# A change to a kernel

A Trainium2 kernel in Tile. Each change is traced through the code before it is run; then its result is given, and at the end why.

## The inputs

From the reference program:

~~~python
kernel_name = 'mk_xattn_seq_d1_seqx_r2_879c67'
_drawn_inputs = setup_inputs
def setup_inputs(seed: int=0):
    np.random.seed(seed)
    _w = jnp.asarray
    def _rec_inputs():
        import jax
        import jax.numpy as jnp
        _rk = jax.random.key(seed)
        x = 7.22e-05 + 1 * jax.random.normal(jax.random.fold_in(_rk, 1), (32, 256, 1024), jnp.float32)
        _lenS = 256 - jax.random.randint(jax.random.fold_in(_rk, 7), (32,), 0, max(1, 256 // 4) + 1, jnp.int32)
        _lenS2 = 256 - jax.random.randint(jax.random.fold_in(_rk, 8), (32,), 0, max(1, 256 // 4) + 1, jnp.int32)
        _ctx_2048P = jax.random.normal(jax.random.fold_in(_rk, 11), (32, 16, 1024), jnp.float32)
        _ctx_2048c = jax.random.dirichlet(jax.random.fold_in(_rk, 511), 0.3 * jnp.ones((16,), jnp.float32), (32, 256))
        _ctx_2048t = jnp.einsum('bsk,bkd->bsd', _ctx_2048c, _ctx_2048P)
        _ctx_2048t = _ctx_2048t * jax.lax.rsqrt(jnp.mean(jnp.square(_ctx_2048t)) + 1e-12) * 0.953939
        ctx_2048 = 4.13588e-05 + 0.999923 * (_ctx_2048t + 0.3 * jax.random.normal(jax.random.fold_in(_rk, 611), (32, 256, 1024), jnp.float32))
        return (x, ctx_2048)
    x, ctx_2048 = _rec_inputs()
    def _L0_xattn_setup():
        import jax, jax.numpy as jnp
        import numpy as np
        B, C, N = (8, 256, 1024)
        key = jax.random.key(seed)
        ks = jax.random.split(key, 7)
        s = 1.0 / np.sqrt(C)
        return {'x': jax.random.normal(ks[0], (B, C, N), dtype=jnp.float32), 'y': jax.random.normal(ks[1], (B, C, N), dtype=jnp.float32), 'w_qk': jax.random.normal(ks[2], (C, C), dtype=jnp.float32) * s, 'w_v': jax.random.normal(ks[3], (C, C), dtype=jnp.float32) * s, 'b_v': jax.random.normal(ks[4], (C,), dtype=jnp.float32) * s, 'w_t': jax.random.normal(ks[5], (C, C), dtype=jnp.float32) * s, 'b_t': jax.random.normal(ks[6], (C,), dtype=jnp.float32) * s}
    _L0_xattn_all = _L0_xattn_setup()
    _L0_xattn_in = {k: v for k, v in _L0_xattn_all.items() if k in ('w_qk', 'w_v', 'b_v', 'w_t', 'b_t')}
    del _L0_xattn_all
    return {'x': x, 'ctx_2048': ctx_2048, 'L0_xattn_w_qk': _L0_xattn_in['w_qk'], 'L0_xattn_w_v': _L0_xattn_in['w_v'], 'L0_xattn_b_v': _L0_xattn_in['b_v'], 'L0_xattn_w_t': _L0_xattn_in['w_t'], 'L0_xattn_b_t': _L0_xattn_in['b_t']}
def setup_inputs(seed=0):
    import zlib
    import numpy as np
    out = dict(_drawn_inputs(seed))
    spreads = {}
    factors = {}
    for name, (base, spread) in spreads.items():
        noise = np.random.default_rng([zlib.crc32(name.encode()), seed]).standard_normal(out[name].shape)
        drawn = base * np.exp(spread * noise) if base else spread * noise
        out[name] = jnp.asarray(drawn.astype(out[name].dtype))
    for name, factor in factors.items():
        out[name] = (out[name] * factor).astype(out[name].dtype)
    return out
~~~

## The kernel

This version passes the check below.

~~~python
from contextlib import ExitStack, nullcontext
import concourse.bass as bass
import concourse.tile as tile
from concourse import mybir
from concourse.bass import ts
from concourse.masks import make_identity
from concourse._compat import with_exitstack
F32 = mybir.dt.float32
F32R = mybir.dt.float32r
AF = mybir.ActivationFunctionType
ALU = mybir.AluOpType
AX = mybir.AxisListType
class Plan:
    SEEN = 0.06
    class Op:
        pass
    def __init__(self):
        self.ops, self.writer, self.readers = [], {}, {}
    def add(self, engine, busy, lag, reads, writes, trace, port=0.0, early=0.0):
        op = Plan.Op()
        op.at, op.engine, op.busy, op.lag, op.port, op.trace = len(self.ops), engine, busy, lag, port, trace
        op.early = early
        op.needs = {}
        def need(other):
            if other is not None and other is not op and not (other.engine == engine == "pe"):
                op.needs[other.at] = other
        for r in reads:
            need(self.writer.get(r))
            if r.startswith("bank"):
                for other in self.readers.get(r, ()):
                    if other.engine != engine:
                        need(other)
        for w in writes:
            need(self.writer.get(w))
            for other in self.readers.get(w, ()):
                need(other)
        for r in reads:
            self.readers.setdefault(r, []).append(op)
        for w in writes:
            self.writer[w] = op
            self.readers[w] = []
        self.ops.append(op)
    def order(self):
        ops = self.ops
        behind, before, last = {}, {}, None
        for op in ops:
            op.feeds = []
        for op in ops:
            for other in op.needs.values():
                other.feeds.append(op)
            if op.engine == "pe":
                if last is not None:
                    behind[last.at], before[op.at] = op, last
                last = op
        for op in reversed(ops):
            due = [f.due - op.busy - op.lag - self.SEEN for f in op.feeds]
            if op.at in behind:
                due.append(behind[op.at].due - op.busy)
            op.due = min(due, default=0.0) - op.early
        left = [len(op.needs) + (op.at in before) for op in ops]
        can = [0.0] * len(ops)
        free, ready, held, out = {}, {}, 0.0, []
        for op in ops:
            free.setdefault(op.engine, 0.0)
            if not left[op.at]:
                ready.setdefault(op.engine, []).append(op)
        while len(out) < len(ops):
            start, engine = min(
                (max(free[e], min(can[op.at] for op in some)), e) for e, some in ready.items() if some
            )
            within = start + self.LOOK
            op = min((o for o in ready[engine] if can[o.at] <= within), key=lambda o: (o.due, o.at))
            ready[engine].remove(op)
            t = max(free[engine], can[op.at])
            busy, done = op.busy, op.busy + op.lag
            if engine == "dve" and op.port and held > t:
                done = held - t + op.port
                busy, held = done, t + done
                free["pool"] = max(free["pool"], held)
            if engine == "pool" and op.port:
                held = t + op.port
            op.start = t
            free[engine] = t + busy
            out.append(op)
            nexts = [(f, t + done + self.SEEN) for f in op.feeds]
            if op.at in behind:
                nexts.append((behind[op.at], t + busy))
            for f, when in nexts:
                can[f.at] = max(can[f.at], when)
                left[f.at] -= 1
                if not left[f.at]:
                    ready.setdefault(f.engine, []).append(f)
        self.span = max(op.start + op.busy + op.lag for op in ops)
        return out
    def emit(self):
        best = None
        for look in (0.0, 0.15, 0.3):
            self.LOOK = look
            out = self.order()
            if best is None or self.span < best[0]:
                best = self.span, out
        self.span, out = best
        for op in out:
            op.trace()
SET_UP = (
    "G x0 x1 fH00 fH10 fH01 fH11 T fR00 fR10 fR01 fR11 Q fL00 fL10 fL01 fL11 y b"
)
FIRST = (
    "V0 V1^ E0 E1 W0^ W1^ E2 X A0 E3 A1 E4 A2 E5 A3 E6 A4 E7 A5 Y2 A6 k1 S Y3 A7 k0 v0 O"
)
STEADY = (
    "V1^ E0 E1 W0^ W1^ E2 X A0 E3 A1 E4 A2 E5 A3 E6 A4 E7 A5 Y2 A6 k1 S Y3 A7 k0 v0 O"
)
LAST = (
    "V1^ E0 E1 E2 A0 E3 A1 E4 A2 E5 A3 E6 A4 R E7 A5 A6 S a0 a1 D0 D1 F0 F1"
)
@with_exitstack
def kernel_body(
    ctx: ExitStack,
    tc: tile.TileContext,
    x: bass.AP,
    y: bass.AP,
    w_qk: bass.AP,
    w_v: bass.AP,
    b_v: bass.AP,
    w_t: bass.AP,
    b_t: bass.AP,
    out: bass.AP,
):
    nc = tc.nc
    B, C, N = x.shape
    P = 128
    KC = C // P
    NT = N // P
    MB = 512
    MH = N // MB
    HT = NT // 2
    EPS = 1e-7
    G32 = 32
    NG = P // G32
    NB = N // G32
    UP = 4096.0
    FORMS = 3
    HIGH, LOW, REST = range(FORMS)
    ORDER = (HIGH, REST, LOW)
    NY = 2
    NE = 3
    const = ctx.enter_context(tc.tile_pool(name="const", bufs=1))
    ps_m = ctx.enter_context(tc.tile_pool(name="ps_m", bufs=1, space=bass.MemoryType.PSUM))
    one = ctx.enter_context(tc.tile_pool(name="one", bufs=1))
    class InOrder:
        def __init__(self, engine):
            self.engine = engine
            self.last = None
        def __getattr__(self, name):
            def call(*args, **kwargs):
                behind = nullcontext() if self.last is None else tc.issue_after(self.last.ins)
                with behind:
                    self.last = getattr(self.engine, name)(*args, **kwargs)
                return self.last
            return call
    pe, dve, act, pool, sync = (InOrder(g) for g in (nc.tensor, nc.vector, nc.scalar, nc.gpsimd, nc.sync))
    plan = Plan()
    def on_pe(count, columns, reads, writes, trace):
        plan.add("pe", count * max(columns / 2400 + 1 / 75, 1 / 9), 0.163, reads, writes, trace)
    def on_act(columns, reads, writes, trace, more=0.0):
        plan.add("act", columns / 1200 + 0.1 + more, 0.09, reads, writes, trace)
    def on_dve(columns, reads, writes, trace):
        plan.add("dve", columns / 960 + 0.16, 0.0, reads, writes, trace)
    def dve_in_sbuf(columns, reads, writes, trace):
        busy = columns / 960 + 0.07
        plan.add("dve", busy, 0.0, reads, writes, trace, port=busy)
    def dve_small(busy, reads, writes, trace):
        plan.add("dve", busy, 0.0, reads, writes, trace)
    def on_pool(columns, reads, writes, trace):
        busy = columns * 2.25 / 1024 + 0.12
        plan.add("pool", busy, 0.0, reads, writes, trace, port=busy)
    def by_sync(landing, reads, writes, trace):
        plan.add("sync", 0.4, landing, reads, writes, trace)
    def by_act(landing, reads, writes, trace):
        plan.add("act", 0.4, landing, reads, writes, trace)
    def by_pool(landing, reads, writes, trace):
        plan.add("pool", 1.2, landing, reads, writes, trace)
    def value(v):
        return v.bitcast(F32)
    def flat(p):
        return p.rearrange("p h m -> p (h m)")
    def accumulate(into, from_):
        pool.dma_start(into, from_, accum_op=ALU.add)
    few = const.tile([P, P], F32, name="few")
    parts = const.tile([P, NB, NG + 1], F32, name="parts")
    sc = const.tile([P, NB, 1], F32, name="sc")
    ubias = const.tile([P, KC, 1], F32, name="ubias")
    xbias = const.tile([P, KC, 1], F32, name="xbias")
    gw, vw, tw = (const.tile([P, FORMS, KC, C], F32R, name=name) for name in ("gw", "vw", "tw"))
    xf = one.tile([P, FORMS, KC, N], F32R, name="xf")
    gf = one.tile([P, FORMS, KC, N], F32R, name="gf")
    uf = [one.tile([P, FORMS, HT * C], F32R, name=f"uf{q}") for q in range(MH)]
    yf = [one.tile([P, FORMS, KC, MB], F32R, name=f"yf{i}") for i in range(NY)]
    ef = [one.tile([P, FORMS, N], F32R, name=f"ef{i}") for i in range(NE)]
    xr = one.tile([P, KC, N], F32, name="xr")
    yr = [one.tile([P, KC, MB], F32, name=f"yr{i}") for i in range(NY)]
    xo = one.tile([P, KC, N], F32, name="xo")
    xe = one.tile([P, KC, N], F32, name="xe")
    z = one.tile([P, KC, N], F32, name="z")
    acc = one.tile([P, N], F32, name="acc")
    rc = one.tile([P, N], F32, name="rc")
    small = one.tile([P, 3, NT, 1], F32, name="small")
    wtb = one.tile([P, KC], F32, name="wtb")
    nbias = one.tile([P, KC, 1], F32, name="nbias")
    banks = ps_m.tile([P, 8, MB], F32, name="banks")
    def pair(j):
        return banks[:, 2 * j : 2 * j + 2]
    def in_pair(j):
        return [f"bank{2 * j}", f"bank{2 * j + 1}"]
    def matmul(into, lhs, rhs, start, stop):
        pe.matmul(into, lhs, rhs, start=start, stop=stop, skip_group_check=True)
    turn = [0, 1]
    def next_pair():
        j = turn.pop(0)
        turn.append(j)
        return j
    def load_y(q, direct=False):
        b, half = divmod(q, MH)
        s = q % NY
        f, r = yf[s], yr[s]
        name = {j: f"yf{s}{j}" for j in ORDER}
        from_ = y[b].rearrange("(k p) n -> p k n", p=P)[:, :, ts(half, MB)]
        by_sync(7.0, [], [f"yr{s}"], lambda: sync.dma_start(r, from_))
        on_act(N, [f"yr{s}"], [name[HIGH]], lambda: act.copy(f[:, HIGH], r))
        if direct:
            on_pool(
                N, [f"yr{s}", name[HIGH]], [name[REST]],
                lambda: pool.tensor_tensor(f[:, REST], r, value(f[:, HIGH]), ALU.subtract),
            )
        else:
            on_act(N, [name[HIGH]], [name[REST]], lambda: act.mul(f[:, REST], value(f[:, HIGH]), -1.0))
            by_pool(9.0, [name[REST]], [name[REST]], lambda: accumulate(f[:, REST], from_))
        on_act(N, [name[HIGH]], [name[LOW]], lambda: act.mul(f[:, LOW], value(f[:, HIGH]), 1.0 / UP))
        if direct:
            on_pool(
                N, [name[LOW], name[REST]], [name[LOW]],
                lambda: pool.tensor_tensor(f[:, LOW], value(f[:, LOW]), value(f[:, REST]), ALU.add),
            )
        else:
            by_pool(
                8.0, [name[LOW], name[REST]], [name[LOW]],
                lambda: accumulate(value(f[:, LOW]), value(f[:, REST])),
            )
    def x_names(j, k, halves=range(MH)):
        return [f"xf{j}{k}{h}" for h in halves]
    def load_x(b):
        for k in range(KC):
            def of(k=k):
                raw = [f"xr{k}{h}" for h in range(MH)]
                by_sync(6.0, [], raw, lambda: sync.dma_start(xr[:, k], x[b, ts(k, P)]))
                on_act(N, raw, x_names(HIGH, k), lambda: act.copy(xf[:, HIGH, k], xr[:, k]))
                on_pool(
                    N, raw + x_names(HIGH, k), x_names(REST, k),
                    lambda: pool.tensor_tensor(xf[:, REST, k], xr[:, k], value(xf[:, HIGH, k]), ALU.subtract),
                )
                on_act(
                    N, x_names(HIGH, k), x_names(LOW, k),
                    lambda: act.mul(xf[:, LOW, k], value(xf[:, HIGH, k]), 1.0 / UP),
                )
                by_pool(
                    9.0, x_names(LOW, k) + x_names(REST, k), x_names(LOW, k),
                    lambda: accumulate(value(xf[:, LOW, k]), value(xf[:, REST, k])),
                )
            of()
    def channels(j_pair, w, w_name, i, first=True, j_order=ORDER):
        both = pair(j_pair)
        for h in range(MH):
            for j in j_order:
                def of(h=h, j=j):
                    for k in range(KC):
                        matmul(
                            both[:, h], w[:, j, k, ts(i, P)], xf[:, j, k, ts(h, MB)],
                            first and j == j_order[0] and k == 0, j == j_order[-1] and k == KC - 1,
                        )
                on_pe(
                    KC, MB, [f"{w_name}{j}{k}" for k in range(KC)] + [f"xf{j}{k}{h}" for k in range(KC)],
                    [in_pair(j_pair)[h]], of,
                )
    def right(j_pair, forms, names):
        p, at = flat(pair(j_pair)), in_pair(j_pair)
        on_act(N, at, names[0], lambda: act.mul(forms[0], p, 1.0 / UP))
        on_dve(
            N, at + names[0], names[1],
            lambda: dve.scalar_tensor_tensor(forms[1], value(forms[0]), -UP, p, ALU.mult, ALU.add),
        )
        on_dve(
            N, at + names[1], names[2],
            lambda: dve.scalar_tensor_tensor(forms[2], p, 1.0 / UP, value(forms[1]), ALU.mult, ALU.subtract),
        )
    def key_forms(j_pair, i):
        right(j_pair, [gf[:, j, i] for j in range(FORMS)], [[f"gf{j}{i}"] for j in range(FORMS)])
    def keys(b, i):
        j = next_pair()
        channels(j, gw, "gw", i)
        key_forms(j, i)
    def values(b, q, j_pair):
        p = pair(j_pair)
        for t in range(HT):
            for j in ORDER:
                def of(t=t, j=j):
                    for k in range(KC):
                        matmul(
                            p[:, t // 2, ts(t % 2, C)], xf[:, j, k, ts(q * HT + t, P)], vw[:, j, k],
                            t % 2 == 0 and j == ORDER[0] and k == 0, j == ORDER[-1] and k == KC - 1,
                        )
                on_pe(
                    KC, C, [f"vw{j}"] + [f"xf{j}{k}{q}" for k in range(KC)], [in_pair(j_pair)[t // 2]], of
                )
        right(j_pair, [uf[q][:, j] for j in range(FORMS)], [[f"uf{q}{j}"] for j in range(FORMS)])
    def straight(b, c, j_pair):
        channels(j_pair, tw, "tw", c)
        p = flat(pair(j_pair))
        on_act(
            N, in_pair(j_pair) + ["bias"], [f"xe{c}"],
            lambda: act.activation(xe[:, c], p, AF.Identity, bias=xbias[:, c], scale=1.0),
        )
    def energy(b, n):
        jp = next_pair()
        s, e = (b * MH + n // HT) % NY, n % NE
        both, at, f = pair(jp), in_pair(jp), ef[n % NE]
        for h in range(MH):
            for j in ORDER:
                def of(h=h, j=j):
                    for k in range(KC):
                        matmul(
                            both[:, h], yf[s][:, j, k, ts(n % HT, P)], gf[:, j, k, ts(h, MB)],
                            j == ORDER[0] and k == 0, j == ORDER[-1] and k == KC - 1,
                        )
                on_pe(KC, MB, [f"yf{s}{j}"] + [f"gf{j}{k}" for k in range(KC)], [at[h]], of)
        p = flat(both)
        low, rs, ri = (small[:, i, n] for i in range(3))
        nm = {i: f"small{i}{n}" for i in range(3)}
        names = {j: [f"ef{e}{j}{h}" for h in range(MH)] for j in ORDER}
        on_dve(N, at, [nm[0]], lambda: dve.tensor_reduce(low, p, AX.X, ALU.min))
        on_act(
            N, at + [nm[0]], at + [nm[1]],
            lambda: act.activation(p, p, AF.Exp, bias=low, scale=-1.0, accum_out=rs), more=0.193,
        )
        dve_small(0.18, [nm[1]], [nm[2]], lambda: dve.reciprocal(ri, rs))
        def halves(h):
            ph, to, a = both[:, h], f[:, :, ts(h, MB)], acc[:, ts(h, MB)]
            high, rest = names[HIGH][h], names[REST][h]
            on_act(MB, [at[h], nm[2]], [high], lambda: act.mul(to[:, HIGH], ph, ri))
            on_dve(
                MB, [at[h], nm[2], high], [rest],
                lambda: dve.scalar_tensor_tensor(
                    to[:, REST], ph, ri, value(to[:, HIGH]), ALU.mult, ALU.subtract
                ),
            )
            if n == 0:
                on_dve(MB, [at[h], nm[2]], [f"acc{h}"], lambda: dve.tensor_scalar(a, ph, ri, None, ALU.mult))
            else:
                on_dve(
                    MB, [at[h], nm[2], f"acc{h}"], [f"acc{h}"],
                    lambda: dve.scalar_tensor_tensor(a, ph, ri, a, ALU.mult, ALU.add),
                )
        for h in range(MH):
            halves(h)
        on_act(N, names[HIGH], names[LOW], lambda: act.mul(f[:, LOW], value(f[:, HIGH]), 1.0 / UP))
        on_pool(
            N, names[LOW] + names[REST], names[LOW],
            lambda: pool.tensor_tensor(f[:, LOW], value(f[:, LOW]), value(f[:, REST]), ALU.add),
        )
    def attention(b, n, channels_=range(KC)):
        u, f = uf[n // HT][:, :, ts(n % HT, C)], ef[n % NE]
        steps = [(j, c, h) for j in ORDER for c in channels_ for h in range(MH)]
        if len(channels_) == 1:
            steps = [(j, c, h) for c in channels_ for h in range(MH) for j in ORDER]
        for j, c, h in steps:
            on_pe(
                1, MB, [f"uf{n // HT}{j}", f"ef{n % NE}{j}{h}"], [in_pair(2 + c)[h]],
                lambda j=j, c=c, h=h: matmul(
                    pair(2 + c)[:, h], u[:, j, ts(c, P)], f[:, j, ts(h, MB)],
                    n == 0 and j == ORDER[0], n == NT - 1 and j == ORDER[-1],
                ),
            )
    def sums(b):
        dve_small(
            1.235, ["acc0", "acc1"], ["parts"],
            lambda: dve.tensor_reduce(
                parts[:, :, 0], acc.rearrange("p (j r) -> p j r", r=G32), AX.X, ALU.add, apply_transpose=True
            ),
        )
        s = sc[:, :, 0]
        def moved(out_, in_):
            dve.tensor_reduce(out_, in_.unsqueeze(2), AX.X, ALU.add)
        def small_ops():
            for a in range(1, NG):
                moved(parts[:G32, :, a], parts[ts(a, G32), :, 0])
            dve.tensor_reduce(s[:G32], parts[:G32], AX.X, ALU.add)
            dve.reciprocal(s[:G32], s[:G32])
            moved(s[G32 : 2 * G32], s[:G32])
            moved(s[2 * G32 :], s[: 2 * G32])
        dve_small(1.4, ["parts"], ["sc", "parts"], small_ops)
        dve_small(
            1.25, ["sc"], ["rc"],
            lambda: dve.transpose(rc.rearrange("p (j r) -> p j r", r=G32), sc.to_broadcast([P, NB, G32])),
        )
    def finish(b):
        for c in range(KC):
            def of(c=c):
                p = flat(pair(2 + c))
                on_dve(
                    N, in_pair(2 + c) + ["rc", "bias"], [f"z{c}"],
                    lambda: dve.scalar_tensor_tensor(z[:, c], p, ubias[:, c], rc, ALU.add, ALU.mult),
                )
                on_pool(
                    N, [f"z{c}", f"xe{c}"], [f"z{c}"],
                    lambda: pool.tensor_tensor(z[:, c], z[:, c], xe[:, c], ALU.add),
                )
                on_act(N, [f"z{c}"], [f"z{c}"], lambda: act.activation(z[:, c], z[:, c], AF.Relu))
                by_sync(6.0, [], [f"xo{c}"], lambda: sync.dma_start(xo[:, c], x[b, ts(c, P)]))
                on_pool(
                    N, [f"z{c}", f"xo{c}"], [f"z{c}"],
                    lambda: pool.tensor_tensor(z[:, c], z[:, c], xo[:, c], ALU.add),
                )
                by_sync(2.6, [f"z{c}"], [f"stored{c}"], lambda: sync.dma_start(out[b, ts(c, P)], z[:, c]))
            of()
    def ready_end(b):
        for c in range(KC):
            def of(c=c):
                by_sync(6.0, [], [f"xo{c}"], lambda: sync.dma_start(xo[:, c], x[b, ts(c, P)]))
                on_act(
                    N, [f"xo{c}", "bias"], [f"xo{c}"],
                    lambda: act.activation(xo[:, c], xo[:, c], AF.Identity, bias=xbias[:, c], scale=1.0),
                )
            of()
    def divided(c):
        for h in range(MH):
            def of(c=c, h=h):
                p = pair(2 + c)[:, h]
                on_dve(
                    MB, [in_pair(2 + c)[h], "rc", "bias"], [in_pair(2 + c)[h]],
                    lambda: dve.scalar_tensor_tensor(p, p, ubias[:, c], rc[:, ts(h, MB)], ALU.add, ALU.mult),
                )
            of()
    def end(b, c):
        p = pair(2 + c)
        for h in range(MH):
            cuts = [(0, MB)] if (c, h) != (KC - 1, MH - 1) else [(0, MB // 2), (MB // 2, MB)]
            for lo, hi in cuts:
                for j in ORDER:
                    def of(h=h, j=j, lo=lo, hi=hi):
                        for k in range(KC):
                            matmul(
                                p[:, h, lo:hi], tw[:, j, k, ts(c, P)], xf[:, j, k, h * MB + lo : h * MB + hi],
                                False, j == ORDER[-1] and k == KC - 1,
                            )
                    on_pe(
                        KC, hi - lo, [f"tw{j}{k}" for k in range(KC)] + [f"xf{j}{k}{h}" for k in range(KC)],
                        [in_pair(2 + c)[h]], of,
                    )
                def piece(h=h, lo=lo, hi=hi):
                    at = slice(h * MB + lo, h * MB + hi)
                    on_dve(
                        hi - lo, [in_pair(2 + c)[h], f"xo{c}", "bias", f"stored{c}"], [f"z{c}{h}{lo}"],
                        lambda: dve.scalar_tensor_tensor(
                            z[:, c, at], p[:, h, lo:hi], nbias[:, c], xo[:, c, at], ALU.max, ALU.add
                        ),
                    )
                    by_sync(
                        2.1, [f"z{c}{h}{lo}"], [],
                        lambda: sync.dma_start(out[b, ts(c, P), at], z[:, c, at]),
                    )
                piece()
    stage = z.rearrange("p k n -> p (k n)")
    work = xe.rearrange("p k n -> p (k n)")
    def two(j):
        return stage[:, 2 * j * C : 2 * (j + 1) * C].rearrange("p (k c) -> p k c", k=KC)
    wqk, wv, wt = two(0), two(1), two(2)
    ident = two(3)[:, 0, :P]
    bt = two(3)[:, 0, P : P + KC].rearrange("p (k o) -> p k o", o=1)
    bv = two(3)[:, 1]
    wtT = acc[:, : KC * C]
    IN_Z = ["z0", "z1"]
    for k, (by, dma) in enumerate(((by_sync, sync), (by_act, act))):
        by(2.9, [], [f"wqk{k}"], lambda k=k, dma=dma: dma.dma_start(wqk[:, k], w_qk[ts(k, P)]))
    for h in range(MH):
        for k, (by, dma) in enumerate(((by_sync, sync), (by_act, act))):
            by(
                3.9 + h, [], [f"xr{k}{h}"],
                lambda k=k, h=h, dma=dma: dma.dma_start(xr[:, k, ts(h, MB)], x[0, ts(k, P), ts(h, MB)]),
            )
    by_sync(6.0, [], ["wt"], lambda: sync.dma_start(wt, w_t.rearrange("(k p) c -> p k c", p=P)))
    by_act(6.0, [], ["wv"], lambda: act.dma_start(wv, w_v.rearrange("(k p) c -> p k c", p=P)))
    plan.add("dve", 0.2, 0.0, [], ["few"], lambda: dve.memset(few, 0.0))
    plan.add("dve", 0.2, 0.0, [], ["parts"], lambda: dve.memset(parts[:, :, NG], EPS))
    plan.add("pool", 0.6, 0.0, [], ["ident"], lambda: make_identity(nc, ident))
    def fp32_on_pe(count, columns, reads, writes, trace):
        plan.add("pe", count * (columns * 4 / 2400 - 0.08), 0.163, reads, writes, trace)
    fp32_on_pe(
        5, P, ["few"], ["bank7"],
        lambda: [pe.matmul(banks[:, 7, :P], few, few, start=True, stop=True) for _ in range(5)],
    )
    def square(bank, left, right, reads, writes):
        for i in range(KC):
            def of(i=i):
                for k in range(KC):
                    matmul(
                        banks[:, bank, ts(i, C)], left[:, k, ts(i, P)], right[:, k],
                        i == 0 and k == 0, k == KC - 1,
                    )
            fp32_on_pe(KC, C, reads, [writes[i], f"bank{bank}"], of)
    def weights(to, name, bank, by, d, d_name, parts_):
        for i in range(parts_):
            n = KC * C // parts_
            at = slice(i * n, (i + 1) * n)
            p, dd = banks[:, bank, at], d[:, at]
            high, low, rest = (to[:, j].rearrange("p k c -> p (k c)")[:, at] for j in range(FORMS))
            ks = [i] if parts_ > 1 else range(KC)
            names = {j: [f"{name}{j}{k}" for k in ks] for j in range(FORMS)}
            from_ = [f"{name}in{k}" for k in ks] + [f"bank{bank}"]
            def of(p=p, dd=dd, high=high, low=low, rest=rest, n=n, names=names, from_=from_, i=i):
                on_act(n, from_, names[HIGH], lambda: act.mul(high, p, by))
                on_dve(
                    n, from_ + names[HIGH] + ["xe0"], [f"{d_name}{i}"],
                    lambda: dve.scalar_tensor_tensor(dd, p, by, value(high), ALU.mult, ALU.subtract),
                )
                dve_in_sbuf(
                    n // 2, [f"{d_name}{i}", "xe0"], names[LOW],
                    lambda: dve.tensor_scalar(low, dd, UP, None, ALU.mult),
                )
                on_dve(
                    n, from_ + names[LOW], names[REST],
                    lambda: dve.scalar_tensor_tensor(rest, p, by, value(low), ALU.mult, ALU.subtract),
                )
            of()
    def first_x(h):
        at = ts(h, MB)
        for k in range(KC):
            def of(k=k):
                high, low, rest = (xf[:, j, k, at] for j in range(FORMS))
                raw, (nh, nl, nr) = xr[:, k, at], (x_names(j, k, (h,)) for j in range(FORMS))
                on_act(MB, [f"xr{k}{h}"], nh, lambda: act.copy(high, raw))
                add = dve_in_sbuf if k == 0 else on_pool
                on = dve if k == 0 else pool
                add(
                    MB, [f"xr{k}{h}"] + nh, nr,
                    lambda: on.tensor_tensor(rest, raw, value(high), ALU.subtract),
                )
                dve_in_sbuf(
                    MB, nh + nr, nl,
                    lambda: dve.scalar_tensor_tensor(
                        low, value(high), 1.0 / UP, value(rest), ALU.mult, ALU.add
                    ),
                )
            of()
    done = {}
    def first_keys(j, k, h):
        done[h] = done.get(h, 0) + 1
        start, stop = done[h] == 1, done[h] == FORMS * KC
        def of():
            for i in range(KC):
                matmul(pair(i)[:, h], gw[:, j, k, ts(i, P)], xf[:, j, k, ts(h, MB)], start, stop)
        on_pe(KC, MB, [f"gw{j}{k}", f"xf{j}{k}{h}"], [f"bank{2 * i + h}" for i in range(KC)], of)
        if all(done.get(g) == FORMS * KC for g in range(MH)):
            for i in range(KC):
                key_forms(i, i)
    def turned():
        def of():
            for i in range(KC):
                for k in range(KC):
                    pe.transpose(banks[:, 5, i * C + k * P : i * C + (k + 1) * P], wt[:, k, ts(i, P)], ident)
        plan.add("pe", 0.6, 0.163, ["wt", "ident", "z1"], ["bank5"], of)
        on_act(KC * C, ["bank5"], ["wtT"], lambda: act.copy(wtT, banks[:, 5]))
        high, low, rest = (tw[:, j].rearrange("p k c -> p (k c)") for j in range(FORMS))
        d = work[:, N : N + KC * C]
        names = [[f"tw{j}{k}" for k in range(KC)] for j in range(FORMS)]
        on_act(KC * C, ["wtT", "acc0", "acc1"], names[HIGH], lambda: act.copy(high, wtT))
        on_pool(
            KC * C, ["wtT", "acc0", "acc1", "xe1"] + names[HIGH], ["twd"],
            lambda: pool.tensor_tensor(d, wtT, value(high), ALU.subtract),
        )
        on_act(KC * C, ["twd", "xe1"], names[LOW], lambda: act.mul(low, d, UP))
        on_pool(
            KC * C, ["wtT", "acc0", "acc1"] + names[LOW], names[REST],
            lambda: pool.tensor_tensor(rest, wtT, value(low), ALU.subtract),
        )
    def value_weights():
        square(
            6, wv, wtT.rearrange("p (k c) -> p k c", k=KC), ["wv", "z0", "wtT", "acc0", "acc1"],
            [f"vwin{i}" for i in range(KC)],
        )
        weights(vw, "vw", 6, -UP, work[:, KC * C : 2 * KC * C], "vwd", 1)
    def biases():
        by_sync(7.0, [], ["bv"], lambda: sync.dma_start(bv, b_v.rearrange("(o c) -> o c", o=1).to_broadcast([P, C])))
        by_sync(7.0, [], ["bt"], lambda: sync.dma_start(bt, b_t.rearrange("(k p o) -> p k o", p=P, o=1)))
        product = work[:, N + KC * C :].rearrange("p (k c) -> p k c", k=KC)
        def of():
            dve.tensor_tensor(product, wt, bv.unsqueeze(1).to_broadcast([P, KC, C]), ALU.mult)
            dve.tensor_reduce(wtb, product, AX.X, ALU.add)
            dve.tensor_scalar(ubias[:, :, 0], wtb, EPS, None, ALU.mult)
            dve.tensor_tensor(xbias[:, :, 0], bt[:, :, 0], wtb, ALU.subtract)
            dve.tensor_scalar(nbias[:, :, 0], xbias[:, :, 0], -1.0, None, ALU.mult)
        plan.add("dve", 2.0, 0.0, ["wt", "bv", "bt", "z1", "xe1"], ["bias"], of)
    def set_up(token):
        if token == "G":
            square(4, wqk, wqk, ["wqk0", "wqk1", "z0"], [f"gwin{i}" for i in range(KC)])
            weights(gw, "gw", 4, -UP, work[:, : KC * C], "gwd", KC)
        elif token == "T":
            turned()
        elif token == "Q":
            value_weights()
        elif token == "b":
            biases()
        elif token[0] == "x":
            first_x(int(token[1]))
        elif token[0] == "f":
            first_keys("HLR".index(token[1]), int(token[2]), int(token[3]))
        elif token == "y":
            load_y(0, direct=True)
            load_y(1)
    upper = [3, 2]
    def high_pair():
        j = upper.pop(0)
        upper.append(j)
        return j
    def do(b, token):
        kind, free = token[0], token.endswith("^")
        n = int(token[1]) if len(token) > 1 else 0
        more = b + 1 < B
        if kind == "E":
            energy(b, n)
        elif kind == "A":
            attention(b, n)
        elif kind == "a":
            attention(b, NT - 1, (n,))
        elif kind == "V":
            values(b, n, high_pair() if free else next_pair())
        elif kind == "W":
            straight(b, n, high_pair() if free else next_pair())
        elif kind == "S":
            sums(b)
        elif kind == "O":
            finish(b)
        elif kind == "R":
            ready_end(b)
        elif kind == "D":
            divided(n)
        elif kind == "F":
            end(b, n)
        elif kind == "Y":
            if 2 * b + n < MH * B:
                load_y(2 * b + n)
        elif kind == "X":
            load_x(b + 1)
        elif kind == "k":
            keys(b + 1, n)
        elif kind == "v":
            values(b + 1, n, next_pair())
        else:
            raise ValueError(token)
    for token in SET_UP.split():
        set_up(token)
    for b in range(B):
        for token in (FIRST if b == 0 else LAST if b == B - 1 else STEADY).split():
            do(b, token)
    plan.emit()
_INS = [
    "x", "ctx_2048", "L0_xattn_w_qk", "L0_xattn_w_v", "L0_xattn_b_v", "L0_xattn_w_t", "L0_xattn_b_t",
]
_OUTS = [((32, 256, 1024), "float32")]
def kernel(**inputs):
    import numpy as _np
    import concourse.bacc as _bacc
    import concourse.tile as _tile
    from concourse import mybir as _mybir
    from concourse.bass_utils import run_bass_kernel_spmd as _run
    nc = _bacc.Bacc("TRN2", target_bir_lowering=False, num_devices=1)
    arrays, args = {}, []
    for name in _INS:
        a = _np.ascontiguousarray(inputs[name])
        arrays[f"in_{name}_dram"] = a
        args.append(nc.dram_tensor(f"in_{name}_dram", a.shape, _mybir.dt.from_np(a.dtype), kind="ExternalInput").ap())
    for i, (shape, dtype) in enumerate(_OUTS):
        dt = _mybir.dt.from_np(_np.dtype(dtype))
        args.append(nc.dram_tensor(f"out_{i}_dram", shape, dt, kind="ExternalOutput").ap())
    with _tile.TileContext(nc) as tc:
        kernel_body(tc, *args)
    r = _run(nc, [arrays], core_ids=[0])
    got = tuple(r.results[0][f"out_{i}_dram"] for i in range(len(_OUTS)))
    return got[0]
~~~

## The check

Each version is built for the chip and then run in the instruction-level simulator with its race detector on. The run must end, and the outputs must be finite and agree with the reference within bounds. A version can fail by a data race, a semaphore race, a deadlock, NaN or inf, wrong values, a read of memory that it has not written, or a refusal by the build. The simulator fills memory that was never written with NaN and refuses most reads of bytes that still belong to an earlier tile. Tile gives a tile its slot at its first write; tiles of one tag take their slots in the order in which the code first writes them, while other ready work may be reordered; a deadlock over slots is found when the kernel is built.

## Change 1, to the kernel above

~~~diff
--- before.py
+++ after.py
@@ -103,16 +103,16 @@
         for op in out:
             op.trace()
 SET_UP = (
-    "G x0 x1 fH00 fH10 fH01 fH11 T fR00 fR10 fR01 fR11 Q fL00 fL10 fL01 fL11 y b"
+    "x1 G fH11 x0 T fL11 fH01 fR00 fH10 fL01 fR10 Q fR11 fH00 b fL10 y fL00 fR01"
 )
 FIRST = (
-    "V0 V1^ E0 E1 W0^ W1^ E2 X A0 E3 A1 E4 A2 E5 A3 E6 A4 E7 A5 Y2 A6 k1 S Y3 A7 k0 v0 O"
+    "V1^ V0 W0^ E0 E1 W1^ E2 A0 E3 A1 A2 E4 E5 A3 E6 A4 E7 Y3 A5 Y2 S X A6 k0 A7 O k1 v0"
 )
 STEADY = (
-    "V1^ E0 E1 W0^ W1^ E2 X A0 E3 A1 E4 A2 E5 A3 E6 A4 E7 A5 Y2 A6 k1 S Y3 A7 k0 v0 O"
+    "W1^ E0 E1 V1^ W0^ X E2 A0 E3 A1 A2 E4 E5 A3 E6 A4 E7 A5 A6 S k1 A7 k0 Y2 Y3 v0 O"
 )
 LAST = (
-    "V1^ E0 E1 E2 A0 E3 A1 E4 A2 E5 A3 E6 A4 R E7 A5 A6 S a0 a1 D0 D1 F0 F1"
+    "E0 E1 V1^ E2 A0 E3 A1 E4 A2 A3 E5 E6 A4 E7 A5 S A6 a0 a1 W0 D1 R F1 G0"
 )
 @with_exitstack
 def kernel_body(
@@ -144,7 +144,7 @@
     HIGH, LOW, REST = range(FORMS)
     ORDER = (HIGH, REST, LOW)
     NY = 2
-    NE = 3
+    NE = 4
     const = ctx.enter_context(tc.tile_pool(name="const", bufs=1))
     ps_m = ctx.enter_context(tc.tile_pool(name="ps_m", bufs=1, space=bass.MemoryType.PSUM))
     one = ctx.enter_context(tc.tile_pool(name="one", bufs=1))
@@ -199,7 +199,7 @@
     yf = [one.tile([P, FORMS, KC, MB], F32R, name=f"yf{i}") for i in range(NY)]
     ef = [one.tile([P, FORMS, N], F32R, name=f"ef{i}") for i in range(NE)]
     xr = one.tile([P, KC, N], F32, name="xr")
-    yr = [one.tile([P, KC, MB], F32, name=f"yr{i}") for i in range(NY)]
+    yr = one.tile([P, KC, MB], F32, name="yr")
     xo = one.tile([P, KC, N], F32, name="xo")
     xe = one.tile([P, KC, N], F32, name="xe")
     z = one.tile([P, KC, N], F32, name="z")
@@ -223,14 +223,14 @@
     def load_y(q, direct=False):
         b, half = divmod(q, MH)
         s = q % NY
-        f, r = yf[s], yr[s]
+        f, r = yf[s], yr
         name = {j: f"yf{s}{j}" for j in ORDER}
         from_ = y[b].rearrange("(k p) n -> p k n", p=P)[:, :, ts(half, MB)]
-        by_sync(7.0, [], [f"yr{s}"], lambda: sync.dma_start(r, from_))
-        on_act(N, [f"yr{s}"], [name[HIGH]], lambda: act.copy(f[:, HIGH], r))
+        by_sync(7.0, [], ["yr"], lambda: sync.dma_start(r, from_))
+        on_act(N, ["yr"], [name[HIGH]], lambda: act.copy(f[:, HIGH], r))
         if direct:
             on_pool(
-                N, [f"yr{s}", name[HIGH]], [name[REST]],
+                N, ["yr", name[HIGH]], [name[REST]],
                 lambda: pool.tensor_tensor(f[:, REST], r, value(f[:, HIGH]), ALU.subtract),
             )
         else:
@@ -426,10 +426,11 @@
         for c in range(KC):
             def of(c=c):
                 by_sync(6.0, [], [f"xo{c}"], lambda: sync.dma_start(xo[:, c], x[b, ts(c, P)]))
-                on_act(
-                    N, [f"xo{c}", "bias"], [f"xo{c}"],
-                    lambda: act.activation(xo[:, c], xo[:, c], AF.Identity, bias=xbias[:, c], scale=1.0),
-                )
+                if c == KC - 1:
+                    on_act(
+                        N, [f"xo{c}", "bias"], [f"xo{c}"],
+                        lambda: act.activation(xo[:, c], xo[:, c], AF.Identity, bias=xbias[:, c], scale=1.0),
+                    )
             of()
     def divided(c):
         for h in range(MH):
@@ -439,6 +440,26 @@
                     MB, [in_pair(2 + c)[h], "rc", "bias"], [in_pair(2 + c)[h]],
                     lambda: dve.scalar_tensor_tensor(p, p, ubias[:, c], rc[:, ts(h, MB)], ALU.add, ALU.mult),
                 )
+            of()
+    def beside(b, c):
+        for h in range(MH):
+            def of(h=h):
+                at = ts(h, MB)
+                p, zh = pair(2 + c)[:, h], z[:, c, at]
+                piece = f"z{c}{h}"
+                on_dve(
+                    MB, [in_pair(2 + c)[h], "rc", "bias", f"stored{c}"], [piece],
+                    lambda: dve.scalar_tensor_tensor(zh, p, ubias[:, c], rc[:, at], ALU.add, ALU.mult),
+                )
+                on_pool(
+                    MB, [piece, f"xe{c}"], [piece],
+                    lambda: pool.tensor_tensor(zh, zh, xe[:, c, at], ALU.add),
+                )
+                dve_in_sbuf(
+                    MB, [piece, f"xo{c}"], [piece],
+                    lambda: dve.scalar_tensor_tensor(zh, zh, 0.0, xo[:, c, at], ALU.max, ALU.add),
+                )
+                by_sync(2.1, [piece], [], lambda: sync.dma_start(out[b, ts(c, P), at], zh))
             of()
     def end(b, c):
         p = pair(2 + c)
@@ -503,31 +524,27 @@
             def of(i=i):
                 for k in range(KC):
                     matmul(
-                        banks[:, bank, ts(i, C)], left[:, k, ts(i, P)], right[:, k],
-                        i == 0 and k == 0, k == KC - 1,
+                        banks[:, bank + i, :C], left[:, k, ts(i, P)], right[:, k], k == 0, k == KC - 1
                     )
-            fp32_on_pe(KC, C, reads, [writes[i], f"bank{bank}"], of)
-    def weights(to, name, bank, by, d, d_name, parts_):
-        for i in range(parts_):
-            n = KC * C // parts_
-            at = slice(i * n, (i + 1) * n)
-            p, dd = banks[:, bank, at], d[:, at]
-            high, low, rest = (to[:, j].rearrange("p k c -> p (k c)")[:, at] for j in range(FORMS))
-            ks = [i] if parts_ > 1 else range(KC)
-            names = {j: [f"{name}{j}{k}" for k in ks] for j in range(FORMS)}
-            from_ = [f"{name}in{k}" for k in ks] + [f"bank{bank}"]
-            def of(p=p, dd=dd, high=high, low=low, rest=rest, n=n, names=names, from_=from_, i=i):
-                on_act(n, from_, names[HIGH], lambda: act.mul(high, p, by))
+            fp32_on_pe(KC, C, reads, [writes[i], f"bank{bank + i}"], of)
+    def weights(to, name, bank, by, d, d_name):
+        for i in range(KC):
+            def of(i=i):
+                p, dd = banks[:, bank + i, :C], d[:, ts(i, C)]
+                high, low, rest = (to[:, j, i] for j in range(FORMS))
+                names = [[f"{name}{j}{i}"] for j in range(FORMS)]
+                from_ = [f"{name}in{i}", f"bank{bank + i}"]
+                on_act(C, from_, names[HIGH], lambda: act.mul(high, p, by))
                 on_dve(
-                    n, from_ + names[HIGH] + ["xe0"], [f"{d_name}{i}"],
+                    C, from_ + names[HIGH] + ["xe0"], [f"{d_name}{i}"],
                     lambda: dve.scalar_tensor_tensor(dd, p, by, value(high), ALU.mult, ALU.subtract),
                 )
                 dve_in_sbuf(
-                    n // 2, [f"{d_name}{i}", "xe0"], names[LOW],
+                    C // 2, [f"{d_name}{i}", "xe0"], names[LOW],
                     lambda: dve.tensor_scalar(low, dd, UP, None, ALU.mult),
                 )
                 on_dve(
-                    n, from_ + names[LOW], names[REST],
+                    C, from_ + names[LOW], names[REST],
                     lambda: dve.scalar_tensor_tensor(rest, p, by, value(low), ALU.mult, ALU.subtract),
                 )
             of()
@@ -566,9 +583,9 @@
         def of():
             for i in range(KC):
                 for k in range(KC):
-                    pe.transpose(banks[:, 5, i * C + k * P : i * C + (k + 1) * P], wt[:, k, ts(i, P)], ident)
-        plan.add("pe", 0.6, 0.163, ["wt", "ident", "z1"], ["bank5"], of)
-        on_act(KC * C, ["bank5"], ["wtT"], lambda: act.copy(wtT, banks[:, 5]))
+                    pe.transpose(banks[:, 7, i * C + k * P : i * C + (k + 1) * P], wt[:, k, ts(i, P)], ident)
+        plan.add("pe", 0.6, 0.163, ["wt", "ident", "z1"], ["bank7"], of)
+        on_act(KC * C, ["bank7"], ["wtT"], lambda: act.copy(wtT, banks[:, 7]))
         high, low, rest = (tw[:, j].rearrange("p k c -> p (k c)") for j in range(FORMS))
         d = work[:, N : N + KC * C]
         names = [[f"tw{j}{k}" for k in range(KC)] for j in range(FORMS)]
@@ -587,7 +604,7 @@
             6, wv, wtT.rearrange("p (k c) -> p k c", k=KC), ["wv", "z0", "wtT", "acc0", "acc1"],
             [f"vwin{i}" for i in range(KC)],
         )
-        weights(vw, "vw", 6, -UP, work[:, KC * C : 2 * KC * C], "vwd", 1)
+        weights(vw, "vw", 6, -UP, work[:, KC * C : 2 * KC * C], "vwd")
     def biases():
         by_sync(7.0, [], ["bv"], lambda: sync.dma_start(bv, b_v.rearrange("(o c) -> o c", o=1).to_broadcast([P, C])))
         by_sync(7.0, [], ["bt"], lambda: sync.dma_start(bt, b_t.rearrange("(k p o) -> p k o", p=P, o=1)))
@@ -602,7 +619,7 @@
     def set_up(token):
         if token == "G":
             square(4, wqk, wqk, ["wqk0", "wqk1", "z0"], [f"gwin{i}" for i in range(KC)])
-            weights(gw, "gw", 4, -UP, work[:, : KC * C], "gwd", KC)
+            weights(gw, "gw", 4, -UP, work[:, : KC * C], "gwd")
         elif token == "T":
             turned()
         elif token == "Q":
@@ -643,6 +660,8 @@
             ready_end(b)
         elif kind == "D":
             divided(n)
+        elif kind == "G":
+            beside(b, n)
         elif kind == "F":
             end(b, n)
         elif kind == "Y":
~~~

### Trace

1. The hunks in order.
- SET_UP, FIRST, STEADY and LAST are reordered. LAST gains `W0` and `G0` and drops `D0` and `F0`.
- `NE` goes from 3 to 4: one more `ef` tile of 3*1024*4 = 12288 bytes.
- `yr` becomes one tile, 4096 bytes less.
- `ready_end` adds the bias to `xo` for c = 1 only.
- `beside` is new: z, xe0, xo0, pair 2.
- `square` writes one bank per i: banks 4 and 5 for G, 6 and 7 for Q.
- `weights` works per k, with names `{name}{j}{i}`.
- `turned` moves from bank 5 to bank 7.

2. SBUF space in bytes per partition.
- const: 3*6144 + 512 + 640 + 128 + two of 32 = 19776.
- one: xf, gf, the two uf and the two yf give 4*24576 = 98304. The four ef give 49152. xr, xo, xe and z give 32768. yr, acc and rc give 12288. The small ones give about 160.
- The sum is about 212448. The Trainium skill gives 224 KiB less 16 KiB of descriptor scratch, about 208 KiB. About 400 bytes remain. It fits on this count; any reserve of the builder is not printed.

3. First keys. For h=1 the tokens are fH11, fL11, fH01, fL01, fR11, fR01: six. For h=0 they are fR00, fH10, fR10, fH00, fL10, fL00: six. `done[h] == 1` gives `start` to fH11 (banks 1 and 3) and fR00 (banks 0 and 2). The sixths, fR01 and fL00, give `stop`. `key_forms` is added once, at fR01. The planner keeps PE operations in trace order, so `start` is emitted first.

4. Banks in set-up. The `few` matmuls and T both write bank 7 from the PE, in order. `act.copy(wtT, banks[:, 7])` reads it. Q's i=1 square writes `bank7`, so it needs that reader. G writes banks 4 and 5 with `k == 0` as start in each, and each bank holds one 256-column group. The Trainium skill says a start clears bits over its own bank only, so no group harms another.

5. Are the vw weights ordered before their readers? `values` reads `f"vw{j}"`, but `weights` writes `vw{j}0` and `vw{j}1`, so the planner has no edge from the name. Before, with one bank and `parts_` = 1, V1^ wrote bank 6 and so waited for every vw form. Now V1^ takes pair 3. Its t = 0 group writes bank 6 and waits only for the readers of i = 0, yet `vw[:, j, k]` also reads k = 1. Only the planned times put the i = 1 forms ahead of it.

6. Those times, roughly. After Q the PE still runs fR11, fH00, fL10, fL00, fR01 at 0.453 each, 2.27 in all. From the end of Q's second square, HIGH1 is done at about 0.62. On the DVE, d0, LOW0, REST0, d1, LOW1, REST1 take 0.43 + 0.20 + 0.43 twice plus gaps, so REST1 starts near 1.8 to 1.9 with a free engine. The first REST matmul of V1^ starts no sooner than 2.27 + 0.24 = 2.51. On an unobstructed DVE the forms are emitted first, by about 0.6.

7. That margin can be eaten. `dve_in_sbuf` waits for `held`, and Pool operations of 1.245 (tw) or 2.37 (y direct) may hold the port; `biases` costs 2.0 on the DVE. If LOW1 waits, a matmul reading `vw[:, REST, 1]` would be traced before its writer and find unwritten bytes. The full schedule, three values of `LOOK` included, cannot be finished by hand. This stays open.

8. One `yr`. The DMA of `load_y(1)` writes `yr` and so needs the act copy and the Pool subtract of `load_y(0)`. The non-direct form accumulates from DRAM, not from `yr`. FIRST runs Y3 before Y2, both after E7; q=3 goes to slot 1 and q=2 to slot 0, as the energies of the next batch expect.

9. Four `ef` slots. E4 writes slot 0 and FIRST has A0 before it; E5 follows A1, E6 follows A2, E7 follows A3. In the next batch E0 writes slot 0, last read by A4. All are tracked under `ef{e}{j}{h}`.

10. Upper pairs. FIRST: V1^ pair 3, W0^ pair 2, W1^ pair 3, all ahead of A0. STEADY has its three ahead of A0 too, LAST its one. `finish` reads the pairs under the bank names, so the next writer waits. X comes after the batch's last xf readers in both FIRST and STEADY, and k0, k1 and v0 come after E7.

11. LAST. W0 writes xe0 = tw·x + xbias through a low pair while xf still holds batch 31. G0 takes pair 2 after a0, computes (p + ubias)*rc, adds xe0, then `max 0, add xo0`. xo0 now carries plain x, as this formula wants. z0 is guarded by `stored0`. Channel 1 keeps D1, biased xo1, and F1 with `max(-bias)`: max(v, -b) + x + b = relu(v + b) + x. F1 accumulates with start False on banks whose bits attention's matmuls set; the Trainium skill says DVE writes leave the bits alone.

12. Operands of `beside`. The DVE reads one PSUM tensor, and Pool touches only SBUF, as it must. The pieces `z00` and `z01` are chained, and both halves are stored, so the output is complete.

13. Weighing. Arithmetic, banks, slots and space close. The riskiest access is V1^'s read of `vw[:, REST, 1]`: no name closes it, only the planned order, with a margin of about 0.6 if the Pool port is free. A failure there would show as a read of unwritten bytes or NaN. The forecast leans slightly to a pass.

Verdict before the run: it passes the check (chance of passing: 59 in 100).

### Result

The version read memory that it had not written, or went out of bounds.

~~~text
RuntimeError: Attempt to read data for sbuf tensor vw_70 (id: 12) accessed memory that's uninitialized
~~~

## Trying a fix

Step 5 names this fault: tensor `vw_70` in the message is `vw`. Id 12 and the message identify no form or element. The new bank per i exposed the old name mismatch. `values` must name both k writers; the other weight readers already do.

~~~diff
--- before.py
+++ after.py
@@ -311,5 +311,6 @@
                         )
                 on_pe(
-                    KC, C, [f"vw{j}"] + [f"xf{j}{k}{q}" for k in range(KC)], [in_pair(j_pair)[t // 2]], of
+                    KC, C, [f"vw{j}{k}" for k in range(KC)] + [f"xf{j}{k}{q}" for k in range(KC)],
+                    [in_pair(j_pair)[t // 2]], of,
                 )
         right(j_pair, [uf[q][:, j] for j in range(FORMS)], [[f"uf{q}{j}"] for j in range(FORMS)])
~~~

Every value matmul now needs both k writers of its form, so the planner emits them first. No tile, bank or byte count changes. All planner edges still run from earlier to later operations, so no cycle arises. The emitted order may shift, and a second missing name elsewhere could show, but the names of the new `yr`, `ef`, `beside` and `end` accesses match on reading. A pass is the likelier outcome. Chance of passing: 88 in 100.

The patched version passed the check.

The pass confirms that the fault is gone and no second one shows. It proves neither the i = 1 victim nor any hunk alone, and the patched version was not run on a chip. The patch cures the fault; `V1^` only loses an overlap that it could not safely have. "The other weight readers already do" is inexact: `first_keys` names just the one k it reads. No other printed reader needs mending.

## Why change 1 failed

`Plan.add` makes edges only from equal name strings, and `emit` calls `trace()` in planned order. Tile builds its dependencies from that traced order, so a read traced before its write gets no wait. Before the change, `V0` came first and pair 0 held it until `key_forms`; `V1^` had the single bank 6. On a chip (not run) the matmul would read stale SBUF bytes and spoil the first batch's values.

The trace in hindsight. Step 5 found the cause, and the forecast then turned it down. Step 6 assumed "an unobstructed DVE" and took a margin of about 0.6 as enough. Step 7 listed the Pool port holds and the 2.0 of `biases`, left the question open, and step 13 still leaned to a pass. A missing edge whose only cover is a modelled time should have weighed more. The printed `order` lets other ready DVE operations with an earlier `due` go first, and stretches a DVE operation that has a `port`, such as LOW1, when `held > t`.

Step 5 also described the earlier protection incompletely. It credits bank 6 through `V1^`, but `FIRST` then began with `V0`, which had no edge to the vw forms and was covered only by the delay on pair 0, after all the `fL` steps. Putting `V1^` first removed that delay. The patched version depends on neither the delay nor the bank.

To carry over. When a hand-written planner orders traces by name strings, match each read name against the names its writers declare. If a writer goes unmatched, list what else orders the pair, and treat any change that removes it, such as one to bank assignment or token order, as a likely read before write.
